# A change to a kernel

A Trainium2 kernel in raw Bass. Each change is traced through the code before it is run; then its result is given, and at the end why.

## The inputs

From the reference program:

~~~python
kernel_name = 'mk_vit_tower_d4_tok_img768_r4_236d19'
~~~

The reference program's inputs, by name, type and shape:

~~~text
x: float32 [16, 3, 96, 96]
L0_tok_W: float32 [768, 192]
L0_tok_b: float32 [192]
L0_attn_w_qkv: float32 [576, 192]
L0_attn_b_qkv: float32 [576]
L0_attn_w_proj: float32 [192, 192]
L0_attn_b_proj: float32 [192]
L0_ffn_w_gate: float32 [192, 16]
L0_ffn_expert_bias: float32 [16]
L0_ffn_wg: float32 [16, 192, 384]
L0_ffn_wu: float32 [16, 192, 384]
L0_ffn_wd: float32 [16, 384, 192]
L0_ffn_swg: float32 [192, 384]
L0_ffn_swu: float32 [192, 384]
L0_ffn_swd: float32 [384, 192]
L1_attn_Wq: float32 [192, 192]
L1_attn_bq: float32 [192]
L1_attn_Wk: float32 [192, 192]
L1_attn_bk: float32 [192]
L1_attn_Wv: float32 [192, 192]
L1_attn_bv: float32 [192]
L1_ffn_wq: float32 [192, 192]
L1_ffn_bq: float32 [192]
L1_ffn_wk: float32 [192, 192]
L1_ffn_bk: float32 [192]
L1_ffn_wv: float32 [192, 192]
L1_ffn_bv: float32 [192]
L1_ffn_wo: float32 [192, 192]
L1_ffn_bo: float32 [192]
L1_ffn_ln1_g: float32 [192]
L1_ffn_ln1_b: float32 [192]
L1_ffn_ln2_g: float32 [192]
L1_ffn_ln2_b: float32 [192]
L1_ffn_fc1_w: float32 [768, 192]
L1_ffn_fc1_b: float32 [768]
L1_ffn_fc2_w: float32 [192, 768]
L1_ffn_fc2_b: float32 [192]
L1_ffn_r_ln_g: float32 [192]
L1_ffn_r_ln_b: float32 [192]
L1_ffn_r_in_w: float32 [128, 192]
L1_ffn_r_in_b: float32 [128]
L1_ffn_r_o1_w: float32 [128, 256]
L1_ffn_r_o1_b: float32 [128]
L1_ffn_r_o2_w: float32 [64, 128]
L1_ffn_r_o2_b: float32 [64]
L1_ffn_r_o3_w: float32 [4, 64]
L1_ffn_r_o3_b: float32 [4]
L1_ffn_lra_down: float32 [3, 64, 192]
L1_ffn_lra_up: float32 [3, 192, 64]
L2_attn_A: float32 [192, 16]
L2_attn_W_delta: float32 [192, 192]
L2_attn_delta_bias: float32 [192]
L2_attn_W_B: float32 [3072, 192]
L2_attn_W_C: float32 [3072, 192]
L2_ffn_Wg: float32 [128, 192]
L2_ffn_e_bias: float32 [128]
L2_ffn_W_gate_up: float32 [128, 192, 928]
L2_ffn_W_down: float32 [128, 464, 192]
L2_ffn_Wsg: float32 [192, 928]
L2_ffn_Wsu: float32 [192, 928]
L2_ffn_Wsd: float32 [928, 192]
L3_attn_W_qkv: float32 [192, 576]
L3_attn_b_qkv: float32 [576]
L3_attn_W_proj: float32 [192, 192]
L3_attn_b_proj: float32 [192]
L3_ffn_gate_w: float32 [192, 16]
L3_ffn_gate_b: float32 [16]
L3_ffn_fc1_w: float32 [16, 192, 384]
L3_ffn_fc1_b: float32 [16, 384]
L3_ffn_ln_w: float32 [16, 384]
L3_ffn_ln_b: float32 [16, 384]
L3_ffn_fc2_w: float32 [16, 384, 192]
L3_ffn_fc2_b: float32 [16, 192]
~~~

## The kernel

This version passes the check below. Parts that the changes do not touch are left out, as marked.

~~~python
from contextlib import ExitStack
import numpy as np
import concourse.bass as bass
from concourse import mybir
F32 = mybir.dt.float32
F32R = mybir.dt.float32r
U32 = mybir.dt.uint32
ALU = mybir.AluOpType
ACT = mybir.ActivationFunctionType
AX = mybir.AxisListType
IMAGES, SEQ, DIM = 16, 36, 192
TOKENS = IMAGES * SEQ
Q = 96
HALF = TOKENS // 2
# ... lines 15 to 21 left out
STATES = 16
SCAN_TILES = 24
# ... lines 24 to 64 left out
        self.nc, self.dram, self.of_layer = nc, dram, []
        self.h = ctx.enter_context(nc.sbuf_tensor("h", [Q, 2, TOKENS], F32))
        self.x_full = ctx.enter_context(nc.sbuf_tensor("xn", [128, 2, TOKENS], F32))
        self.xn = self.x_full[0:Q, :, :]
        self.psum = ctx.enter_context(nc.psum_tensor("bank", [128, 8 * 512], F32))
        self.bank = [self.psum[:, 512 * i:512 * i + 512] for i in range(8)]
        self.loaded = {g: ctx.enter_context(nc.semaphore(f"loaded_{g}")) for g in GROUPS}
        self.zero = ctx.enter_context(nc.sbuf_tensor("zero", [128, ZEROS * DIM], F32))
# ... lines 73 to 85 left out
    def pair(self, i):
        return cols(self.psum[:, 1024 * i:1024 * i + 1024], 2)
    def sem(self, name):
        s = self.nc.alloc_semaphore(name)
        self.of_layer.append(s)
        return s
    def load_table(self, func):
        at = self.table_loads
# ... lines 94 to 99 left out
def cols(ap, n):
    return ap.rearrange("p (n m) -> p n m", n=n)
def spread(ap, axis, n):
    a = ap.unsqueeze(axis)
    shape = list(a.shape)
    shape[axis] = n
    return a.broadcast_to(shape)
def chained(eng, sem):
    count = [0]
    def link(ins):
        count[0] += 1
        ins.then_inc(sem, 1)
        eng.wait_ge(sem, count[0])
    return link
def load_all(T):
    nc = T.nc
    with ExitStack() as ctx:
# ... lines 117 to 120 left out
        block = ctx.enter_context(nc.Block())
        W = cols(T.p["tokW"], PATCH_K)
        @block.sync
        def _(sp):
            sp.dma_start(T.packed["tok"][:, :], T.dram["tok"]).then_inc(T.loaded["tok"], 16)
            sp.dma_start(wtok[:, 0:3, :], T.dram["patches"][:, 0:3, :]).then_inc(patches_in, 16)
            sp.dma_start(wtok[:, 3:6, :], T.dram["patches"][:, 3:6, :]).then_inc(patches_in, 16)
            for g in GROUPS:
                if g != "tok":
                    sp.dma_start(T.packed[g][:, :], T.dram[g]).then_inc(T.loaded[g], 16)
            sp.wait_ge(zero_ready, 1)
            for k, m in MOE.items():
                for r in range(0, m["rows"] // 128, ZEROS):
                    n = min(ZEROS, m["rows"] // 128 - r)
                    sp.dma_start(T.rows[k][128 * r:128 * (r + n), :].rearrange("(p a) d -> p (a d)", p=128),
                                 T.zero[:, 0:n * DIM]).then_inc(T.zeroed, 16)
            sp.wait_ge(T.loaded["const"], 16)
        @block.vector
        def _(dve):
            dve.memset(T.zero[:, :], 0.0).then_inc(zero_ready, 1)
            dve.memset(T.x_full[Q:128, :, :], 0.0)
        @block.tensor
        def _(pe):
            pe.wait_ge(T.loaded["tok"], 16)
            pe.wait_ge(patches_in, 32)
            for u in range(4):
                m, s = u // 2, HALF * (u % 2)
                for k in range(PATCH_K):
                    mm = pe.matmul(T.bank[u][0:Q, 0:HALF], W[:, k, Q * m:Q * m + Q], wtok[:, k, s:s + HALF],
                                   start=(k == 0), stop=(k == PATCH_K - 1))
                mm.then_inc(products, 1)
        @block.scalar
        def _(act):
            for u in range(4):
                m, s = u // 2, HALF * (u % 2)
                act.wait_ge(products, u + 1)
                act.activation(T.h[:, m, s:s + HALF], T.bank[u][0:Q, 0:HALF], ACT.Identity,
                               bias=T.p["tokb"][:, m:m + 1])
def wake(T, bank, n):
    for _ in range(n):
        T.nc.tensor.matmul(bank[:, :], T.p["ones"], T.packed["const"][:, 0:512], start=True, stop=True)
def layer_norm(T, name, x, out, meanwhile=None, on_pool=None, affine=(), func=None):
# ... lines 163 to 179 left out
        block = ctx.enter_context(nc.Block())
        if meanwhile:
            @block.sync
            def _(sp):
                meanwhile(sp)
        if on_pool:
            @block.gpsimd
            def _(pool):
                on_pool(pool)
# ... lines 189 to 249 left out
def linear(T, name, outs, terms, lhsT, rhs, by_act=None, by_dve=None, size=Q, after=None, on_pool=None):
# ... lines 251 to 258 left out
        block = ctx.enter_context(nc.Block())
        @block.tensor
        def _(pe):
            for u, (m, at) in enumerate(units):
                if u >= 8:
                    if on_act[u - 8]:
                        pe.wait_ge(act_took, sum(on_act[:u - 7]))
                    else:
                        pe.wait_ge(dve_took, u - 7 - sum(on_act[:u - 7]))
                for k in range(terms):
                    mm = pe.matmul(T.bank[u % 8][0:sizes[m], 0:HALF], lhsT(m, k), rhs(k, at),
                                   start=(k == 0), stop=(k == terms - 1))
                mm.then_inc(products, 1)
        @block.scalar
        def _(act):
            for u, (m, at) in enumerate(units):
                if on_act[u]:
                    act.wait_ge(products, u + 1)
                    by_act(m, at, T.bank[u % 8][0:sizes[m], 0:HALF]).then_inc(act_took, 1)
        @block.vector
        def _(dve):
            for u, (m, at) in enumerate(units):
                if not on_act[u]:
                    dve.wait_ge(products, u + 1)
                    by_dve(m, at, T.bank[u % 8][0:sizes[m], 0:HALF]).then_inc(dve_took, 1)
        if after or on_pool:
            @block.gpsimd
            def _(pool):
                if on_pool:
                    on_pool(pool)
                if after:
                    for u, (m, at) in enumerate(units):
                        pool.wait_ge(dve_took, u + 1)
                        after(m, at)
def values_by_token(T, name, x, w, v, group, bias=None, clear=None):
    nc = T.nc
    units = TOKENS // group // 2
    with ExitStack() as ctx:
        products = T.sem(f"{name}_products")
        taken = T.sem(f"{name}_taken")
        cleared = T.sem(f"{name}_cleared")
        block = ctx.enter_context(nc.Block())
        if clear is not None:
            @block.gpsimd
            def _(pool):
                pool.memset(clear, 0.0).then_inc(cleared, 1)
        @block.tensor
        def _(pe):
            for u in range(units):
                if u >= 8:
                    pe.wait_ge(taken, u - 7)
                for j in range(2):
                    at = group * (2 * u + j)
                    for c in range(2):
                        mm = pe.matmul(T.bank[u % 8][0:group, DIM * j:DIM * j + DIM], x[:, c, at:at + group], w[:, c, :],
                                       start=(c == 0), stop=(c == 1))
                mm.then_inc(products, 1)
        @block.vector
        def _(dve):
            if clear is not None:
                dve.wait_ge(cleared, 1)
            for u in range(units):
                dve.wait_ge(products, u + 1)
                got = cols(T.bank[u % 8][0:group, 0:2 * DIM], 2)
                if bias is None:
                    dve.tensor_copy(v[:, 2 * u:2 * u + 2, :], got).then_inc(taken, 1)
                else:
                    dve.tensor_tensor(v[:, 2 * u:2 * u + 2, :], got, spread(bias, 1, 2), ALU.add).then_inc(taken, 1)
def wide_attention(T, name, qk, v, softmax_scale, linear_scale, take):
    nc = T.nc
    per = PAIRS // 2
    with ExitStack() as ctx:
# ... lines 331 to 334 left out
        sem = lambda what: T.sem(f"{name}_{what}")
        scored, lowered, exps, probs, turned, turned_in, summed = map(
            sem, ("scored", "lowered", "exps", "probs", "turned", "turned_in", "summed"))
        step = sem("dve_step")
        block = ctx.enter_context(nc.Block())
# ... lines 340 to 392 left out
        def _(act):
            if softmax_scale:
                for g in range(2):
                    part = sm[:, per * g:per * g + per, :]
                    act.wait_ge(lowered, g + 1)
                    act.activation(part, part, ACT.Exp, scale=softmax_scale).then_inc(exps, 1)
                for g in range(2):
                    act.wait_ge(turned, g + 1)
                    act.copy(probs_t[:, per * g:per * g + per, :], cols(T.bank[2 + g][0:PAIR, 0:PAIR * per], per))\
                        .then_inc(turned_in, 1)
def head_attention(T, name, qk, v, vb, att, sparse):
# ... lines 404 to 409 left out
    with ExitStack() as ctx:
        def sb(what, shape, dt=F32):
            return ctx.enter_context(nc.sbuf_tensor(f"{name}_{what}", shape, dt))
        sem = lambda what: T.sem(f"{name}_{what}")
# ... lines 414 to 422 left out
        spread_q, scored, sc_in, lowered, exps, probs, turned, cleared, pt_in, pv, pv_out, mixed, step = map(
            sem, ("spread_q", "scored", "sc_in", "lowered", "exps", "probs", "turned", "cleared", "pt_in", "pv",
                  "pv_out", "mixed", "dve_step"))
        block = ctx.enter_context(nc.Block())
        @block.gpsimd
        def _(pool):
            pool.memset(pt[:, :, :], 0.0).then_inc(cleared, 1)
# ... lines 430 to 565 left out
def biased(T, out, bias, func=ACT.Identity):
    def take(m, at, psum):
        return T.nc.scalar.activation(out[:, m, at], psum, func, bias=bias[:, m:m + 1])
    return take
def layer0_attention(T):
    nc, p = T.nc, T.p
    with ExitStack() as ctx:
# ... lines 573 to 576 left out
        linear(T, "a0_qk_proj", 4, 2, lambda m, k: w[:, k, Q * m:Q * m + Q], lambda k, at: T.x_full[:, k, at],
               by_act=biased(T, qk, p["l0qkvb"]))
# ... lines 579 to 582 left out
        w2 = cols(p["l0proj"], 2)
# ... lines 584 to 596 left out
def layer1_block(T):
    nc, p = T.nc, T.p
    with ExitStack() as outer:
# ... lines 600 to 606 left out
        with ExitStack() as ctx:
            def sb(what, shape):
                return ctx.enter_context(nc.sbuf_tensor(f"b1_{what}", shape, F32))
# ... lines 610 to 619 left out
            linear(T, "b1_rin", 1, 2, lambda m, k: win[:, k, :], lambda k, at: yr[:, k, at],
                   by_act=biased(T, e, p["rinb"], ACT.Gelu), size=128)
            summed = T.sem("b1_summed")
            with nc.Block() as block:
                @block.vector
                def _(dve):
                    ev = e[:, 0, :].rearrange("p (b t) -> p b t", b=IMAGES)
                    dve.tensor_reduce(g[:, :], ev[:, :, 1:SEQ], AX.X, ALU.add).then_inc(summed, 1)
                    dve.wait_ge(summed, 1)
                    dve.tensor_scalar(gb[:, 0, :].rearrange("p (b t) -> p b t", b=IMAGES), spread(g[:, :], 2, SEQ),
                                      1.0 / (SEQ - 1), None, ALU.mult)
            wo1 = cols(p["ro1"], 2)
            linear(T, "b1_ro1", 1, 2, lambda m, k: wo1[:, k, :], lambda k, at: (e if k == 0 else gb)[:, 0, at],
                   by_act=biased(T, h1, p["ro1b"], ACT.Gelu), size=128)
            linear(T, "b1_ro2", 1, 1, lambda m, k: p["ro2"], lambda k, at: h1[:, 0, at],
                   by_act=biased(T, h2, p["ro2b"], ACT.Gelu), size=64)
# ... lines 636 to 640 left out
                def _(dve):
                    for b in range(2):
                        dve.tensor_tensor(bits[:, b, :], lg[:, 2 * b + 1, :], lg[:, 2 * b, :], ALU.is_gt)\
                            .then_inc(chosen, 1)
                    dve.wait_ge(chosen, 2)
                    for b in range(2):
                        dve.memset(bits[:, b, :].rearrange("p (b t) -> p b t", b=IMAGES)[:, :, 0:1], 1.0)
        with ExitStack() as ctx:
            def sb(what, shape):
                return ctx.enter_context(nc.sbuf_tensor(f"b1_{what}", shape, F32))
# ... lines 651 to 659 left out
            linear(T, "b1_wo", 2, 2, lambda m, k: wo[:, k, Q * m:Q * m + Q], lambda k, at: att[:, k, at],
                   by_dve=lambda m, at, psum: nc.vector.scalar_tensor_tensor(
                       res[:, m, at], psum, p["mob"][:, m:m + 1], bits[0:Q, 0, at], ALU.add, ALU.mult),
                   after=add_unit(T, res, x))
        with ExitStack() as ctx:
            def sb(what, shape):
                return ctx.enter_context(nc.sbuf_tensor(f"b1_{what}", shape, F32))
# ... lines 667 to 679 left out
            w1, w2 = cols(T.full["fc1"], 2), cols(p["fc2"], 6)
            linear(T, "b1_fc1", 6, 2, lambda m, k: w1[:, k, 128 * m:128 * m + 128], lambda k, at: xf[:, k, at],
                   by_act=biased(T, mid, p["fc1b"], ACT.Gelu), size=128)
            linear(T, "b1_fc2", 2, 6, lambda m, k: w2[:, k, Q * m:Q * m + Q], lambda k, at: mid[:, k, at],
                   by_dve=lambda m, at, psum: nc.vector.scalar_tensor_tensor(
                       ff[:, m, at], psum, p["fc2b"][:, m:m + 1], bits[0:Q, 1, at], ALU.add, ALU.mult),
                   after=add_unit(T, res, ff))
        with ExitStack() as ctx:
            def sb(what, shape):
                return ctx.enter_context(nc.sbuf_tensor(f"b1_{what}", shape, F32))
            d01 = sb("d01", [128, TOKENS])
            d2 = sb("d2", [64, TOKENS])
            def take_down(m, at, psum):
                out, chosen = ((d01, sel[:, 0, :]), (d2, sel[0:64, 1, :]))[m]
                return nc.vector.tensor_tensor(out[:, at], psum, chosen[:, at], ALU.mult)
            down = cols(p["ldown"], 2)
            linear(T, "b1_down", 2, 2, lambda m, k: down[:, k, 128 * m:min(128 * m + 128, DIM)], lambda k, at: res[:, k, at],
                   by_dve=take_down, size=[128, 64],
                   on_pool=lambda pool: pool.tensor_tensor(T.h[:, :, :], T.h[:, :, :], res[:, :, :], ALU.add))
            linear(T, "b1_up", 2, 2, lambda m, k: (p["lup01"] if k == 0 else p["lup2"])[:, Q * m:Q * m + Q],
                   lambda k, at: (d01 if k == 0 else d2)[:, at],
                   by_dve=lambda m, at, psum: nc.vector.tensor_tensor(T.h[:, m, at], T.h[:, m, at], psum, ALU.add))
def add_unit(T, out, x):
    def add(m, at):
        return T.nc.gpsimd.tensor_tensor(out[:, m, at], out[:, m, at], x[:, m, at], ALU.add)
# ... lines 705 to 784 stand in the diff
                rest = of(t)
                first, last = (t == 2, t == n_tiles - 1) if rest else (t == 0, t == n_tiles - 2)
# ... lines 787 to 797 stand in the diff
                if t + 1 < n_tiles:
                    pe.wait_ge(low, t + 2)
                    pe.wait_ge(b_out, t + 1)
                    project(t + 1, 0, b_made)
# ... lines 802 to 807 stand in the diff
            pe.wait_ge(y_out, 2)
            for s in range(2):
                at = slice(HALF * s, HALF * s + HALF)
                pe.matmul(T.bank[s][0:Q, 0:HALF], p["ident"][:, 0:Q], y_wide[:, at], start=True, stop=True)
                pe.matmul(T.bank[2 + s][0:Q, 0:HALF], p["wide2h"], y_wide[:, at], start=True, stop=False)
                mm = pe.matmul(T.bank[2 + s][0:Q, 0:HALF], p["rest2h"], y_rest[:, at], start=False, stop=True)
                mm.then_inc(y_laid, 1)
# ... lines 815 to 873 stand in the diff
            for s in range(2):
                dve.wait_ge(y_laid, s + 1)
                for c in range(2):
                    at = slice(HALF * s, HALF * s + HALF)
                    dve.tensor_tensor(T.h[:, c, at], T.h[:, c, at], T.bank[2 * c + s][0:Q, 0:HALF], ALU.add)
def experts(T, key):
    nc, m = T.nc, MOE[key]
    K, B, N = m["top"], m["blocks"], m["width"] // m["chunks"]
    C = m["chunks"] * m["shared"]
    with ExitStack() as ctx:
        def sb(what, shape, dt=F32):
            return ctx.enter_context(nc.sbuf_tensor(f"{key}_{what}", shape, dt))
# ... lines 886 to 890 left out
        xt = sb("xt", [TILE, TILES, DIM])
        scattered = [T.sem(f"{key}_scattered{i}") for i in range(2)]
        with ExitStack() as inner:
            first, second = T.dram[f"{key}s1"], T.dram[f"{key}s2"]
            s1 = inner.enter_context(nc.sbuf_tensor(f"{key}_s1", [128, first.shape[1]], F32))
            s2 = inner.enter_context(nc.sbuf_tensor(f"{key}_s2", list(second.shape), F32))
            def meanwhile(sp):
                sp.dma_start(s1[0:Q, :], first).then_inc(shared_in, 16)
                sp.dma_start(s2[:, :], second).then_inc(shared_in, 16)
                sp.wait_ge(T.loaded[f"{key}a"], 16)
                sp.wait_ge(T.zeroed, 16 * sum(-(-x["rows"] // (128 * ZEROS)) for x in MOE.values()))
                sp.wait_ge(shared_in, 32)
# ... lines 903 to 907 left out
def route(T, key, weight, slot, fetch, plan, s1, s2, xt, scattered):
    nc, p, m = T.nc, T.p, MOE[key]
    E, K, B, R, CAP = m["experts"], m["top"], m["blocks"], m["block"], m["cap"]
    N = m["width"] // m["chunks"]
    C = m["chunks"] * m["shared"]
# ... lines 913 to 919 left out
    with ExitStack() as ctx:
        def sb(what, shape, dt=F32):
            return ctx.enter_context(nc.sbuf_tensor(f"{key}_{what}", shape, dt))
        sem = lambda what: T.sem(f"{key}_{what}")
# ... lines 924 to 928 left out
        before = sb("before_tile", [TILE, TILES + 1, E])
# ... lines 930 to 934 left out
        count, over, nblk, first, last = sb("count", [128, 1]), sb("over", [128, TILES]), sb("nblk", [128, 1]), sb("first", [128, 1]), sb("last", [128, 1])
        member, member2 = sb("member", [128, B]), sb("member2", [128, B])
        start_row = sb("start_row", [TILE, E])
        hid = sb("s_hid", [N, C, TOKENS])
        upv = sb("s_up", [N, C, TOKENS]) if not normed else sb("s_xc", [N, C, TOKENS])
        if normed:
            stat_s, eps = sb("s_stat", [N, 2, HALF]), sb("s_eps", [128, 1])
            mean_made, mean_in, centred, squared, var_made, dev_in, inverted, scaled, eps_set = map(
                sem, ("s_mean_made", "s_mean_in", "s_centred", "s_squared", "s_var_made", "s_dev_in", "s_inverted",
                      "s_scaled", "s_eps_set"))
        (x_turned, xt_in, logits_made, scored, soft, masked, located, counted, blocks_known, starts_made, members,
         planned, step, s_made, s_out, s_hidden, s_down, slots_known) = map(
            sem, ("x_turned", "xt_in", "logits_made", "scored", "soft", "masked", "located", "counted", "blocks_known",
                  "starts_made", "members", "planned", "dve_step", "s_made", "s_out", "s_hidden", "s_down",
                  "slots_known"))
# ... lines 950 to 956 stand in the diff
            for g in range(2):
                for j in range(HT):
                    i = HT * g + j
                    for c in range(2):
                        mm = pe.matmul(T.bank[g][0:TILE, E * j:E * j + E], T.xn[:, c, TILE * i:TILE * i + TILE],
                                       w[:, c, :], start=(c == 0), stop=(c == 1))
                mm.then_inc(logits_made, 1)
            for i in range(TILES):
                for c in range(2):
                    mm = pe.transpose(T.bank[5 + i // 2][0:TILE, DIM * (i % 2) + Q * c:DIM * (i % 2) + Q * c + Q],
                                      T.xn[:, c, TILE * i:TILE * i + TILE], p["ident"][0:Q, 0:Q])
# ... lines 968 to 1034 left out
        def _(act):
# ... lines 1036 to 1056 left out
            if normed:
# ... lines 1058 to 1068 left out
                for s in range(2):
                    at = slice(HALF * s, HALF * s + HALF)
                    act.wait_ge(scaled, s + 1)
                    for f in range(C):
                        gain = C * DIM + C + f
                        ins = act.activation(upv[:, f, at], hid[:, f, at], ACT.Identity, scale=s2[:, gain:gain + 1],
                                             bias=s2[:, gain + C:gain + C + 1])
# ... lines 1076 to 1100 left out
        def _(dve):
# ... lines 1102 to 1194 left out
            if normed:
                for s in range(2):
                    dve.wait_ge(dev_in, s + 1)
                    dve.reciprocal(stat_s[:, s, :], stat_s[:, s, :]).then_inc(inverted, 1)
# ... lines 1199 to 1207 left out
def scatter(pool, rows, xt, slot, k, scattered):
    for i in range(TILES):
        pool.indirect_dma_start(rows[:, :], bass.IndirectOffsetOnAxis(ap=slot[:, k, i:i + 1], axis=0),
                                xt[:, i, :], None).then_inc(scattered, 16)
def run_blocks(T, key, rows, plan, xt_rows, slot, scattered):
    nc, p, m = T.nc, T.p, MOE[key]
    B, R, I, C, K, group = m["blocks"], m["block"], m["width"], m["chunks"], m["top"], m["group"]
    N = I // C
    normed = key == "L3"
    w1_d, w2_d = T.dram[f"{key}w1"], T.dram[f"{key}w2"]
    W1, W2 = w1_d.shape[2], w2_d.shape[2]
    EXPERTS = w1_d.shape[0]
    product = [T.bank[2 * j] for j in range(STEP)]
    other = [T.bank[2 * j + 1] for j in range(STEP)]
    with ExitStack() as ctx:
        def sb(what, shape, n=STEP):
# ... lines 1224 to 1230 stand in the diff
            eps = ctx.enter_context(nc.sbuf_tensor(f"{key}_eps", [128, 1], F32))
        loaded = [sem(f"loaded{j}") for j in range(BUFS)]
        stored = [sem(f"stored{j}") for j in range(STEP)]
        turned, xt_in, gate, up, acted, hidden, down, y_in = map(
            sem, ("turned", "xtb_in", "gate", "up", "acted", "hidden", "down", "y_in"))
        means, centred, squared, variances, deviated, inverted, scaled, pool_seen, eps_set = map(
# ... lines 1237 to 1239 left out
        block = ctx.enter_context(nc.Block())
# ... lines 1241 to 1252 left out
        def _(sp):
            sp.sem_inc(down, BUFS)
            def step(r, q, s):
                for j in range(STEP):
                    b = q * STEP + j
                    e = sp.value_load(plan[0:1, bass.ds(b, 1)], min_val=0, max_val=EXPERTS - 1)
                    sp.wait_ge(down, b + 1)
                    sp.dma_start(w1[s + j][0:Q, :], w1_d[bass.ds(e, 1), :, :].rearrange("e p n -> (e p) n"))\
                        .then_inc(loaded[s + j], 16)
                    sp.dma_start(w2[s + j][:, :], w2_d[bass.ds(e, 1), :, :].rearrange("e p n -> (e p) n"))\
                        .then_inc(loaded[s + j], 16)
                    if normed:
                        sp.dma_start(yb2[s + j][:, :], T.dram["L3b2"][bass.ds(e, 1), :]).then_inc(loaded[s + j], 16)
                sp.wait_ge(scattered[0], 16 * (K - 1) * TILES)
                sp.wait_ge(scattered[1], 16 * TILES)
                for j in range(STEP):
                    sp.dma_start(xr[s + j][:, :], rows[bass.ds((q * STEP + j) * R, R), :]).then_inc(loaded[s + j], 16)
            steps_in_use(sp, step)
        @block.tensor
        def _(pe):
# ... lines 1273 to 1275 left out
            pe.wait_ge(padded, STEP + BUFS)
            def step(r, q, s):
                for j in range(STEP):
                    pe.wait_ge(loaded[s + j], r * loads + loads)
# ... lines 1280 to 1294 left out
                if normed:
                    for j in range(STEP):
                        pe.wait_ge(acted, q * STEP + j + 1)
                        for f in range(C):
                            mm = pe.matmul(other[j][0:N, 0:R], p["mean384"], hid[j][:, f, :],
                                           start=(f == 0), stop=(f == C - 1))
                        mm.then_inc(means, 1)
                    for j in range(STEP):
                        pe.wait_ge(squared, q * STEP + j + 1)
                        for f in range(C):
                            mm = pe.matmul(other[j][0:N, R:2 * R], p["mean384"], sq[j][:, f, :],
                                           start=(f == 0), stop=(f == C - 1))
                        mm.then_inc(variances, 1)
# ... lines 1308 to 1314 stand in the diff
                        mm = pe.matmul(product[j][0:R, 0:DIM], act_out[j][:, f, :], w[:, f, :],
                                       start=(f == 0 and not normed), stop=(f == C - 1))
                    mm.then_inc(down, 1)
            steps_in_use(pe, step)
        @block.scalar
        def _(act):
# ... lines 1321 to 1324 left out
            def step(r, q, s):
                for j in range(STEP):
                    act.wait_ge(gate, q * STEP + j + 1)
                    got = cols(product[j][0:N, 0:C * R], C)
                    if not normed:
                        act.activation(hid[j][:, :, :], got, ACT.Silu).then_inc(acted, 1)
                    else:
                        for f in range(C):
                            ins = act.activation(hid[j][:, f, :], got[:, f, :], ACT.Gelu,
                                                 bias=w2[s + j][:, C * DIM + f:C * DIM + f + 1])
                        ins.then_inc(acted, 1)
                if normed:
                    T.load_table(ACT.Sqrt)
                    for j in range(STEP):
                        act.wait_ge(centred, q * STEP + j + 1)
                        act.activation(sq[j][:, :, :], act_out[j][:, :, :], ACT.Square).then_inc(squared, 1)
# ... lines 1341 to 1345 left out
                for j in range(STEP):
                    act.wait_ge(down, q * STEP + j + BUFS + 1)
                    act.wait_ge(stored[j], q * 16 + 16)
                    act.copy(y[j][:, :], product[j][0:R, 0:DIM]).then_inc(y_in, 1)
                    act.wait_ge(y_in, q * STEP + j + STEP + 1)
                    act.dma_start(rows[bass.ds((q * STEP + j) * R, R), :], y[j][:, :]).then_inc(stored[j], 16)
# ... lines 1352 to 1356 left out
        def _(dve):
            if normed:
                dve.memset(eps[:, :], EPS).then_inc(eps_set, 1)
            for j in range(STEP):
                dve.memset(xt[j][Q:128, :, :], 0.0).then_inc(padded, 1)
            for j in range(BUFS):
                dve.memset(w1[j][Q:128, :], 0.0).then_inc(padded, 1)
            def step(r, q, s):
                for j in range(STEP):
                    dve.wait_ge(turned, q * STEP + j + 1)
                    dve.tensor_copy(xt[j][0:Q, :, :], cols(other[j][0:Q, 0:2 * R], 2)).then_inc(xt_in, 1)
# ... lines 1368 to 1386 left out
        def _(pool):
            for k in range(m["early"], K):
                scatter(pool, rows, xt_rows, slot, k, scattered[k == K - 1])
            if normed:
                def step(r, q, s):
                    for j in range(STEP):
                        pool.wait_ge(scaled, q * STEP + j + 1)
                        pool.sem_inc(pool_seen, 1)
                        for f in range(C):
                            gain = C * DIM + C + f
                            ins = pool.tensor_scalar(act_out[j][:, f, :], hid[j][:, f, :], w2[s + j][:, gain:gain + 1],
                                                     w2[s + j][:, gain + C:gain + C + 1], ALU.mult, ALU.add)
                        ins.then_inc(hidden, 1)
                steps_in_use(pool, step)
# ... lines 1401 to 1404 left out
        def sb(what, shape):
            return ctx.enter_context(nc.sbuf_tensor(f"{key}_{what}", shape, F32))
        sem = lambda what: T.sem(f"{key}_{what}")
# ... lines 1408 to 1412 left out
        block = ctx.enter_context(nc.Block())
        @block.gpsimd
        def _(pool):
            for i in range(TILES):
                for k in range(K):
                    pool.indirect_dma_start(got[:, k, i, :], None, rows[0:m["rows"], :],
                                            bass.IndirectOffsetOnAxis(ap=fetch[:, k, i:i + 1], axis=0))\
                        .then_inc(fetched[i], 16)
# ... lines 1421 to 1441 left out
        def _(pe):
            for half in range(2):
                if half:
                    wake(T, T.bank[7], WARM)
                for c in range(2):
                    for j in range(HT):
                        pe.wait_ge(added, K * (HT * half + j + 1))
                        mm = pe.transpose(T.bank[2 * half + c][0:Q, TILE * j:TILE * j + TILE],
                                          acc[:, HT * half + j, Q * c:Q * c + Q], p["ident"][0:TILE, 0:TILE])
                    mm.then_inc(turned, 1)
def layer3_attention(T):
    nc, p = T.nc, T.p
    with ExitStack() as ctx:
        def sb(what, shape):
            return ctx.enter_context(nc.sbuf_tensor(f"a3_{what}", shape, F32))
        qk, v, att = sb("qk", [Q, 4, TOKENS]), sb("v", [128, IMAGES, DIM]), sb("att", [Q, 2, TOKENS])
        w = cols(T.full["aqkv"], 2)
        linear(T, "a3_qk", 4, 2, lambda m, k: w[:, k, Q * m:Q * m + Q], lambda k, at: T.x_full[:, k, at],
               by_act=biased(T, qk, p["aqkvb"]))
# ... lines 1461 to 1463 left out
        w2 = cols(p["aproj"], 2)
# ... lines 1465 to 1473 left out
        block = ctx.enter_context(nc.Block())
        @block.tensor
        def _(pe):
            for i in range(TILES):
                for c in range(2):
                    mm = pe.transpose(T.bank[i // 2][0:TILE, DIM * (i % 2) + Q * c:DIM * (i % 2) + Q * c + Q],
                                      T.h[:, c, TILE * i:TILE * i + TILE], p["ident"][0:Q, 0:Q])
                if i % 2:
                    mm.then_inc(turned, 1)
        @block.vector
        def _(dve):
            for u in range(TILES // 2):
                dve.wait_ge(turned, u + 1)
                dve.tensor_copy(out[:, 2 * u:2 * u + 2, :], cols(T.bank[u][0:TILE, 0:2 * DIM], 2)).then_inc(taken, 1)
        @block.sync
        def _(sp):
            sp.wait_ge(taken, TILES // 2)
            sp.dma_start(T.dram["out"].rearrange("(i p) d -> p i d", p=TILE), out[:, :, :]).then_inc(stored, 16)
            sp.wait_ge(stored, 16)
STAGES = ["tok", "L0a", "L0f", "L1a", "L1f", "L2a", "L2f", "L3a", "L3f"]
def build(nc, dram, stages=STAGES):
    with ExitStack() as ctx:
        T = Tower(nc, ctx, dram)
# ... lines 1497 to 1516 left out
def constants():
    i = np.arange(128)
    pair = np.arange(PAIR) // SEQ
# ... lines 1520 to 1531 left out
def scan_channels():
    d, n = np.zeros((SCAN_TILES, 128), int), np.zeros((SCAN_TILES, 128), int)
    lane = np.arange(128)
    for t in range(SCAN_TILES):
        pair, r = t // 3, t % 3
# ... lines 1537 to 1539 left out
def layout(x):
# ... lines 1541 to 1543 left out
    f.update(tokW=chunks(x["L0_tok_W"], 128), tokb=vec(x["L0_tok_b"]),
             l0qkv=fm(x["L0_attn_w_qkv"].T), l0qkvb=vec(x["L0_attn_b_qkv"]), l0proj=fm(x["L0_attn_w_proj"].T),
             l0projb=vec(x["L0_attn_b_proj"]), L0gate=fm(x["L0_ffn_w_gate"]), L0gateb=rows(x["L0_ffn_expert_bias"], TILE),
             l1q=fm(x["L1_attn_Wq"].T), l1k=fm(x["L1_attn_Wk"].T), l1v=fm(x["L1_attn_Wv"].T),
             l1qkb=vec(x["L1_attn_bq"], x["L1_attn_bk"]), l1vb=rows(x["L1_attn_bv"], PAIR))
    b = {k[7:]: v for k, v in x.items() if k.startswith("L1_ffn_")}
    f.update(mq=fm(b["wq"].T), mk=fm(b["wk"].T), mv=fm(b["wv"].T), mo=fm(b["wo"].T), mqkvb=vec(b["bq"], b["bk"], b["bv"]),
             mob=vec(b["bo"]), ln1=vec(b["ln1_g"], b["ln1_b"]), ln2=vec(b["ln2_g"], b["ln2_b"]),
             rln=vec(b["r_ln_g"], b["r_ln_b"]), fc1=fm(b["fc1_w"].T), fc1b=b["fc1_b"].reshape(6, 128).T,
             fc2=chunks(b["fc2_w"].T, 128), fc2b=vec(b["fc2_b"]), rin=fm(b["r_in_w"].T), rinb=b["r_in_b"][:, None],
             ro1=chunks(b["r_o1_w"].T, 128), ro1b=b["r_o1_b"][:, None], ro2=b["r_o2_w"].T, ro2b=b["r_o2_b"][:, None],
             ro3=b["r_o3_w"].T, ro3b=rows(b["r_o3_b"], 128), ldown=fm(b["lra_down"].reshape(192, DIM).T),
             lup01=b["lra_up"][:2].transpose(0, 2, 1).reshape(128, DIM), lup2=b["lra_up"][2].T)
    A = x["L2_attn_A"]
    wide_and_rest = np.concatenate([np.arange(DIM), np.arange(128, DIM)])
    at_d, at_n = scan_channels()
    i, j, k = np.arange(Q)[:, None], np.arange(128), np.arange(128)[:, None]
    f.update(sD=fm(x["L2_attn_W_delta"].T[:, wide_and_rest]), sDb=x["L2_attn_delta_bias"][wide_and_rest].reshape(2, 128).T,
             sA=A[at_d, at_n].T,
             xsel=np.concatenate([i == j, i + Q == j, i + Q == 128 + j % 64], axis=1),
             restsum=k % 64 == np.arange(64), wide2h=k - Q == np.arange(Q), rest2h=k[:64] + 128 - Q == np.arange(Q),
# ... lines 1565 to 1568 left out
    for g, items in GROUPS.items():
        t = out[g] = np.zeros((128, WIDTHS[g]), np.float32)
        at = 0
        for name, parts, n in items:
            t[0:parts, at:at + n] = f[name]
# ... lines 1574 to 1585 stand in the diff
    out["L0s2"] = second(x["L0_ffn_swd"][None], 128)[0]
    out["L2w1"] = first(x["L2_ffn_W_gate_up"])
    out["L2w2"] = second(x["L2_ffn_W_down"], 116)
    out["L2s1"] = first(np.concatenate([x["L2_ffn_Wsg"], x["L2_ffn_Wsu"]], axis=1)[None])[0]
    out["L2s2"] = second(x["L2_ffn_Wsd"][None], 116)[0]
    out["L3w1"] = first(x["L3_ffn_fc1_w"])
    cols3 = [x[k].reshape(16, 3, 128).transpose(0, 2, 1) for k in ("L3_ffn_fc1_b", "L3_ffn_ln_w", "L3_ffn_ln_b")]
    out["L3w2"] = np.concatenate([second(x["L3_ffn_fc2_w"], 128)] + cols3, axis=2)
    out["L3s1"], out["L3s2"] = out["L3w1"][0], out["L3w2"][0]
    out["L3b2"] = x["L3_ffn_fc2_b"]
    return {k: np.ascontiguousarray(v) for k, v in out.items()}
def kernel(**inputs):
# ... lines 1598 to 1601 left out
    dram = {k: nc.dram_tensor(f"in_{k}", a.shape, F32, kind="ExternalInput").ap() for k, a in arrays.items()}
    dram["out"] = nc.dram_tensor("out_h", (TOKENS, DIM), F32, kind="ExternalOutput").ap()
# ... lines 1604 to 1606 left out
~~~

## The check

Each version is built for the chip and then run in the instruction-level simulator with its race detector on. The run must end, and the outputs must be finite and agree with the reference within bounds. A version can fail by a data race, a semaphore race, a deadlock, NaN or inf, wrong values, a read of memory that it has not written, or a refusal by the build. The simulator fills memory that was never written with NaN and refuses most reads of bytes that still belong to an earlier tile.

## Change 1, to the kernel above

~~~diff
--- before.py
+++ after.py
@@ -705,80 +705,58 @@
     return add
 def selective_scan(T):
     nc, p = T.nc, T.p
-    n_tiles = SCAN_TILES
+    n_tiles, NB, NW = SCAN_TILES, 3, 4
+    WIDE_AT, REST_AT = 2, 3
     with ExitStack() as ctx:
         def sb(what, shape, dt=F32):
             return ctx.enter_context(nc.sbuf_tensor(f"ssm_{what}", shape, dt))
         sem = lambda what: T.sem(f"ssm_{what}")
-        pre, mag, delta, xs = (sb(x, [128, 2, TOKENS]) for x in ("pre", "mag", "delta", "xs"))
+        relu, mag, delta, xs = (sb(x, [128, 2, TOKENS]) for x in ("relu", "mag", "delta", "xs"))
         inv_a = sb("inv_a", [128, n_tiles])
-        wbc = [sb(f"wbc{i}", [128, 4 * 128]) for i in range(3)]
-        w_high = [sb(f"w_high{i}", [128, 4 * 128], F32R) for i in range(2)]
-        w_low = [sb(f"w_low{i}", [128, 4 * 128], F32R) for i in range(2)]
-        x_high, x_low = (sb(x, [128, 2, TOKENS], F32R) for x in ("x_high", "x_low"))
-        decay, bsel, bx, drive, state, out = ([sb(f"{x}{i}", [128, TOKENS]) for i in range(2)]
+        wbc = [sb(f"wbc{i}", [128, 512]) for i in range(NW)]
+        w_high = [sb(f"w_high{i}", [128, 512], F32R) for i in range(NW)]
+        w_low = [sb(f"w_low{i}", [128, 512], F32R) for i in range(NW)]
+        x_high, x_low, x_mixed, x_top = (sb(x, [128, TOKENS], F32R) for x in ("x_high", "x_low", "x_mixed", "x_top"))
+        decay, bsel, bx, drive, state, out = ([sb(f"{x}{i}", [128, TOKENS]) for i in range(NB)]
                                               for x in ("decay", "bsel", "bx", "drive", "state", "out"))
         y_wide, y_rest = sb("y_wide", [128, TOKENS]), sb("y_rest", [64, TOKENS])
-        loaded = [sem(f"loaded{i}") for i in range(3)]
+        loaded = [sem(f"loaded{i}") for i in range(NW)]
+        (laid, pre_made, abs_made, relu_made, soft, delta_made, xs_in, x_split, high, low, b_made, c_made, decayed, b_out,
+         bx_made, driven, reset, scanned, read_out, summed, y_out, y_laid) = map(
+            sem, ("laid", "pre_made", "abs_made", "relu_made", "soft", "delta_made", "xs_in", "x_split", "high", "low",
+                  "b_made", "c_made", "decayed", "b_out", "bx_made", "driven", "reset", "scanned", "read_out", "summed",
+                  "y_out", "y_laid"))
         wd = cols(T.full["sD"], 2)
-        linear(T, "ssm_delta", 2, 2, lambda m, k: wd[:, k, 128 * m:128 * m + 128], lambda k, at: T.x_full[:, k, at],
-               by_act=biased(T, pre, p["sDb"]), size=128)
-        soft, high_x, cleared, laid = sem("soft"), sem("high_x"), sem("cleared"), sem("laid")
-        def load(sp, t):
-            sp.dma_start(wbc[t % 3][0:Q, :], T.dram["wBC"][t, :, :]).then_inc(loaded[t % 3], 16)
-        with nc.Block() as block:
-            @block.tensor
-            def _(pe):
-                for j in range(2):
-                    for s in range(2):
-                        for c in range(j, 2):
-                            mm = pe.matmul(T.bank[4 + 2 * j + s][:, 0:HALF], p["xsel"][:, 128 * (c + j):128 * (c + j) + 128],
-                                           T.xn[:, c, HALF * s:HALF * s + HALF], start=(c == j), stop=(c == 1))
-                    mm.then_inc(laid, 1)
-            @block.scalar
-            def _(act):
-                link = chained(act, soft)
-                link(act.activation(mag[:, :, :], pre[:, :, :], ACT.Abs))
-                link(act.activation(mag[:, :, :], mag[:, :, :], ACT.Exp, scale=-1.0))
-                link(act.activation(mag[:, :, :], mag[:, :, :], ACT.Ln, bias=1.0))
-            @block.vector
-            def _(dve):
-                for j in range(3):
-                    dve.memset(wbc[j][Q:128, :], 0.0).then_inc(cleared, 1)
-                dve.reciprocal(inv_a[:, :], p["sA"])
-                dve.tensor_copy(x_high[:, :, :], T.x_full[:, :, :]).then_inc(high_x, 1)
-                dve.wait_ge(high_x, 1)
-                dve.tensor_tensor(x_low[:, :, :], T.x_full[:, :, :], x_high[:, :, :], ALU.subtract)
-                for j in range(2):
-                    dve.wait_ge(laid, j + 1)
-                    dve.tensor_copy(cols(xs[:, j, :], 2), T.pair(2 + j)[:, :, 0:HALF])
-                dve.wait_ge(soft, 3)
-                dve.scalar_tensor_tensor(delta[:, :, :], pre[:, :, :], 0.0, mag[:, :, :], ALU.max, ALU.add)
-            @block.sync
-            def _(sp):
-                for t in range(3):
-                    load(sp, t)
-        high, low, b_made, c_made, decayed, b_out, bx_made, driven, reset, scanned, read_out, summed, y_out, y_laid = map(
-            sem, ("high", "low", "b_made", "c_made", "decayed", "b_out", "bx_made", "driven", "reset", "scanned", "read_out",
-                  "summed", "y_out", "y_laid"))
         block = ctx.enter_context(nc.Block())
-        B_AT, C_AT, WIDE_AT, REST_AT = 0, 1, 2, 3
         def of(t):
             return int(t % 3 == 2)
         @block.sync
         def _(sp):
-            for t in range(3, n_tiles):
-                sp.wait_ge(low, t - 2)
-                load(sp, t)
+            for t in range(n_tiles):
+                if t >= NW:
+                    sp.wait_ge(low, t - NW + 1)
+                sp.dma_start(wbc[t % NW][:, :], T.dram["wBC"][t, :, :]).then_inc(loaded[t % NW], 16)
         @block.tensor
         def _(pe):
-            def project(t, a, made):
+            for j in range(2):
+                for s in range(2):
+                    for c in range(j, 2):
+                        mm = pe.matmul(T.bank[2 * j + s][:, 0:HALF], p["xsel"][:, 128 * (c + j):128 * (c + j) + 128],
+                                       T.xn[:, c, HALF * s:HALF * s + HALF], start=(c == j), stop=(c == 1))
+                mm.then_inc(laid, 1)
+            for m in range(2):
                 for s in range(2):
                     for k in range(2):
-                        w_at = 128 * (2 * a + k)
-                        for n, (w, x) in enumerate(((w_high, x_high), (w_high, x_low), (w_low, x_high))):
-                            mm = pe.matmul(T.bank[2 * (C_AT if a else B_AT) + s][:, 0:HALF], w[t % 2][:, w_at:w_at + 128],
-                                           x[:, k, HALF * s:HALF * s + HALF], start=(k == 0 and n == 0), stop=(k == 1 and n == 2))
+                        mm = pe.matmul(T.bank[4 + 2 * m + s][:, 0:HALF], wd[:, k, 128 * m:128 * m + 128],
+                                       T.x_full[:, k, HALF * s:HALF * s + HALF], start=(k == 0), stop=(k == 1))
+                mm.then_inc(pre_made, 1)
+            def project(t, a, made):
+                terms = ((w_high, 0, x_high), (w_high, 0, x_low), (w_low, 0, x_high), (w_high, 1, x_mixed), (w_low, 1, x_top))
+                for s in range(2):
+                    for n, (w, k, x) in enumerate(terms):
+                        at = 256 * k + 128 * a
+                        mm = pe.matmul(T.bank[2 * a + s][:, 0:HALF], w[t % NW][:, at:at + 128],
+                                       x[:, HALF * s:HALF * s + HALF], start=(n == 0), stop=(n == len(terms) - 1))
                 mm.then_inc(made, 1)
             def sum_states(t):
                 pe.wait_ge(read_out, t + 1)
@@ -787,11 +765,13 @@
                 for s in range(2):
                     if rest:
                         mm = pe.matmul(T.bank[2 * REST_AT + s][0:64, 0:HALF], p["restsum"],
-                                       out[t % 2][:, HALF * s:HALF * s + HALF], start=first, stop=last)
+                                       out[t % NB][:, HALF * s:HALF * s + HALF], start=first, stop=last)
                     else:
                         mm = pe.matmul(T.bank[2 * WIDE_AT + s][:, 0:HALF], p["ident"],
-                                       out[t % 2][:, HALF * s:HALF * s + HALF], start=first, stop=last)
+                                       out[t % NB][:, HALF * s:HALF * s + HALF], start=first, stop=last)
                 mm.then_inc(summed, 1)
+            pe.wait_ge(xs_in, 2)
+            pe.wait_ge(x_split, 5)
             pe.wait_ge(low, 1)
             project(0, 0, b_made)
             for t in range(n_tiles):
@@ -802,6 +782,9 @@
                 if t:
                     pe.wait_ge(read_out, t)
                 project(t, 1, c_made)
+                if t == 1:
+                    pe.wait_ge(abs_made, 2)
+                    pe.wait_ge(relu_made, 2)
                 if t:
                     sum_states(t - 1)
             sum_states(n_tiles - 1)
@@ -815,59 +798,93 @@
         @block.scalar
         def _(act):
             def split_high(t):
-                act.wait_ge(loaded[t % 3], 16 * (t // 3) + 16)
-                if t >= 2:
-                    act.wait_ge(c_made, t - 1)
-                act.copy(w_high[t % 2][:, :], wbc[t % 3][:, :]).then_inc(high, 1)
-            act.wait_ge(cleared, 3)
+                act.wait_ge(loaded[t % NW], 16 * (t // NW) + 16)
+                if t >= NW:
+                    act.wait_ge(c_made, t - NW + 1)
+                act.copy(w_high[t % NW][:, :], wbc[t % NW][:, :]).then_inc(high, 1)
             split_high(0)
             split_high(1)
+            for m in range(2):
+                act.wait_ge(pre_made, m + 1)
+                act.activation(cols(mag[:, m, :], 2), T.pair(2 + m)[:, :, 0:HALF], ACT.Abs, bias=p["sDb"][:, m:m + 1])\
+                    .then_inc(abs_made, 1)
+            act.wait_ge(abs_made, 2)
+            act.activation(mag[:, :, :], mag[:, :, :], ACT.Exp, scale=-1.0).then_inc(soft, 1)
+            act.wait_ge(soft, 1)
+            act.activation(mag[:, :, :], mag[:, :, :], ACT.Ln, bias=1.0).then_inc(soft, 1)
+            split_high(2)
             for t in range(n_tiles):
-                if t >= 2:
-                    act.wait_ge(scanned, t - 1)
-                act.activation(decay[t % 2][:, :], delta[:, of(t), :], ACT.Exp, scale=p["sA"][:, t:t + 1]).then_inc(decayed, 1)
-                if t >= 2:
-                    act.wait_ge(bx_made, t - 1)
+                if t >= NB:
+                    act.wait_ge(bx_made, t - NB + 1)
                 act.wait_ge(b_made, t + 1)
-                act.activation(cols(bsel[t % 2][:, :], 2), T.pair(B_AT)[:, :, 0:HALF], ACT.Copy, scale=inv_a[:, t:t + 1])\
+                act.activation(cols(bsel[t % NB][:, :], 2), T.pair(0)[:, :, 0:HALF], ACT.Copy, scale=inv_a[:, t:t + 1])\
                     .then_inc(b_out, 1)
-                if t + 2 < n_tiles:
-                    split_high(t + 2)
+                if t == 0:
+                    act.wait_ge(delta_made, 1)
+                if t >= NB:
+                    act.wait_ge(scanned, t - NB + 1)
+                act.activation(decay[t % NB][:, :], delta[:, of(t), :], ACT.Exp, scale=p["sA"][:, t:t + 1]).then_inc(decayed, 1)
+                if t + 3 < n_tiles:
+                    split_high(t + 3)
             act.wait_ge(summed, n_tiles)
             act.copy(cols(y_rest[:, :], 2), T.pair(REST_AT)[0:64, :, 0:HALF]).then_inc(y_out, 1)
         @block.gpsimd
         def _(pool):
             def split_low(t):
                 pool.wait_ge(high, t + 1)
-                pool.tensor_tensor(w_low[t % 2][:, :], wbc[t % 3][:, :], w_high[t % 2][:, :], ALU.subtract).then_inc(low, 1)
+                if t >= NW:
+                    pool.wait_ge(c_made, t - NW + 1)
+                pool.tensor_tensor(w_low[t % NW][:, :], wbc[t % NW][:, :], w_high[t % NW][:, :], ALU.subtract).then_inc(low, 1)
             split_low(0)
             split_low(1)
+            split_low(2)
             for t in range(n_tiles):
-                if t >= 2:
-                    pool.wait_ge(driven, t - 1)
+                if t >= NB:
+                    pool.wait_ge(driven, t - NB + 1)
                 pool.wait_ge(b_out, t + 1)
-                pool.tensor_tensor(bx[t % 2][:, :], bsel[t % 2][:, :], xs[:, of(t), :], ALU.mult).then_inc(bx_made, 1)
-                if t + 2 < n_tiles:
-                    split_low(t + 2)
+                if t == 0:
+                    pool.wait_ge(xs_in, 2)
+                pool.tensor_tensor(bx[t % NB][:, :], bsel[t % NB][:, :], xs[:, of(t), :], ALU.mult).then_inc(bx_made, 1)
+                if t + 3 < n_tiles:
+                    split_low(t + 3)
         @block.vector
         def _(dve):
+            dve.tensor_copy(x_top[64:128, :], T.zero[64:128, 0:TOKENS]).then_inc(x_split, 1)
+            dve.reciprocal(inv_a[:, :], p["sA"])
+            for j in range(2):
+                dve.wait_ge(laid, j + 1)
+                dve.tensor_copy(cols(xs[:, j, :], 2), T.pair(j)[:, :, 0:HALF]).then_inc(xs_in, 1)
+            dve.wait_ge(xs_in, 2)
+            dve.tensor_copy(x_high[:, :], xs[:, 0, :]).then_inc(x_split, 1)
+            dve.tensor_copy(x_mixed[:, :], xs[:, 1, :]).then_inc(x_split, 1)
+            dve.wait_ge(x_split, 3)
+            dve.tensor_tensor(x_low[:, :], xs[:, 0, :], x_high[:, :], ALU.subtract).then_inc(x_split, 1)
+            dve.tensor_copy(x_top[0:64, :], x_mixed[0:64, :])
+            dve.tensor_tensor(x_mixed[64:128, :], xs[64:128, 1, :], x_mixed[64:128, :], ALU.subtract).then_inc(x_split, 1)
+            for m in range(2):
+                dve.wait_ge(pre_made, m + 1)
+                dve.tensor_scalar(cols(relu[:, m, :], 2), T.pair(2 + m)[:, :, 0:HALF], p["sDb"][:, m:m + 1], 0.0, ALU.add, ALU.max)\
+                    .then_inc(relu_made, 1)
+            dve.wait_ge(relu_made, 2)
+            dve.wait_ge(soft, 2)
+            dve.tensor_tensor(delta[:, :, :], relu[:, :, :], mag[:, :, :], ALU.add).then_inc(delta_made, 1)
             for t in range(n_tiles):
-                d, st = decay[t % 2], state[t % 2]
+                d, st = decay[t % NB], state[t % NB]
                 dve.wait_ge(decayed, t + 1)
                 dve.wait_ge(bx_made, t + 1)
-                dve.scalar_tensor_tensor(drive[t % 2][:, :], d[:, :], 1.0, bx[t % 2][:, :], ALU.subtract, ALU.mult)\
+                dve.scalar_tensor_tensor(drive[t % NB][:, :], d[:, :], 1.0, bx[t % NB][:, :], ALU.subtract, ALU.mult)\
                     .then_inc(driven, 1)
                 dve.wait_ge(driven, t + 1)
                 dve.memset(d[:, :].rearrange("p (b t) -> p b t", t=SEQ)[:, :, 0:1], 0.0).then_inc(reset, 1)
                 dve.wait_ge(reset, t + 1)
-                if t >= 2:
-                    dve.wait_ge(read_out, t - 1)
-                dve.tensor_tensor_scan(st[:, :], d[:, :], drive[t % 2][:, :], 0.0, ALU.mult, ALU.add).then_inc(scanned, 1)
+                if t >= NB:
+                    dve.wait_ge(read_out, t - NB + 1)
+                dve.tensor_tensor_scan(st[:, :], d[:, :], drive[t % NB][:, :], 0.0, ALU.mult, ALU.add).then_inc(scanned, 1)
                 dve.wait_ge(scanned, t + 1)
                 dve.wait_ge(c_made, t + 1)
-                if t >= 2:
-                    dve.wait_ge(summed, t - 1)
-                dve.tensor_tensor(cols(out[t % 2][:, :], 2), cols(st[:, :], 2), T.pair(C_AT)[:, :, 0:HALF], ALU.mult)\
+                if t >= NB:
+                    dve.wait_ge(summed, t - NB + 1)
+                dve.tensor_tensor(cols(out[t % NB][:, :], 2), cols(st[:, :], 2), T.pair(1)[:, :, 0:HALF], ALU.mult)\
                     .then_inc(read_out, 1)
             dve.wait_ge(summed, n_tiles)
             dve.tensor_copy(cols(y_wide[:, :], 2), T.pair(WIDE_AT)[:, :, 0:HALF]).then_inc(y_out, 1)
@@ -950,7 +967,7 @@
         block = ctx.enter_context(nc.Block())
         w = cols(p[f"{key}gate"], 2)
         w1 = cols(s1[:, :], 2)
-        w2 = cols(s2[:, 0:C * DIM], C)
+        w2 = cols(s2[0:N, 0:C * DIM], C)
         WIDE = C * N
         @block.tensor
         def _(pe):
@@ -1224,7 +1241,7 @@
             return [ctx.enter_context(nc.sbuf_tensor(f"{key}_{what}{j}", shape, F32)) for j in range(n)]
         sem = lambda what: T.sem(f"{key}_{what}")
         BUFS = SETS * STEP
-        w1, w2, xr, xt, hid, act_out, y = (sb("w1", [128, W1], BUFS), sb("w2", [N, W2], BUFS), sb("xr", [R, DIM], BUFS),
+        w1, w2, xr, xt, hid, act_out, y = (sb("w1", [128, W1], BUFS), sb("w2", [128, W2], BUFS), sb("xr", [R, DIM], BUFS),
                                            sb("xtb", [128, 2, R]), sb("hid", [N, C, R]), sb("act", [N, C, R]), sb("yb", [R, DIM]))
         if normed:
             sq, sd, yb2 = sb("sq", [N, C, R]), sb("sd", [N, R]), sb("b2", [1, DIM], BUFS)
@@ -1308,7 +1325,7 @@
                     wake(T, product[STEP - 1], BRIDGE)
                 for j in range(STEP):
                     pe.wait_ge(hidden, q * STEP + j + 1)
-                    w = cols(w2[s + j][:, 0:C * DIM], C)
+                    w = cols(w2[s + j][0:N, 0:C * DIM], C)
                     if normed:
                         pe.matmul(product[j][0:R, 0:DIM], p["ones"][0:1, 0:R], yb2[s + j][:, :], start=True, stop=False)
                     for f in range(C):
@@ -1574,12 +1591,14 @@
             at += n
     im = x["x"].reshape(IMAGES, 3, 6, 16, 6, 16).transpose(1, 3, 5, 0, 2, 4).reshape(PATCH_K, 128, TOKENS)
     out["patches"] = np.ascontiguousarray(im.transpose(1, 0, 2))
-    bc = np.stack([x["L2_attn_W_B"], x["L2_attn_W_C"]]).reshape(2, DIM, STATES, 2, Q)[:, at_d, at_n]
-    out["wBC"] = bc.transpose(1, 4, 0, 3, 2).reshape(SCAN_TILES, Q, 4 * 128)
+    bc = np.stack([x["L2_attn_W_B"], x["L2_attn_W_C"]]).reshape(2, DIM, STATES, DIM)[:, at_d, at_n]
+    rows_of = np.concatenate([np.arange(128), 128 + np.arange(128) % 64])
+    out["wBC"] = bc[:, :, :, rows_of].reshape(2, SCAN_TILES, 128, 2, 128).transpose(1, 4, 3, 0, 2).reshape(SCAN_TILES, 128, 512)
     def first(w):
         return w.reshape(w.shape[0], 2, Q, w.shape[2]).transpose(0, 2, 1, 3).reshape(w.shape[0], Q, -1)
     def second(w, n):
-        return w.reshape(w.shape[0], -1, n, DIM).transpose(0, 2, 1, 3).reshape(w.shape[0], n, -1)
+        w = w.reshape(w.shape[0], -1, n, DIM).transpose(0, 2, 1, 3).reshape(w.shape[0], n, -1)
+        return np.concatenate([w, np.zeros((w.shape[0], 128 - n, w.shape[2]), w.dtype)], axis=1)
     out["L0w1"] = first(np.concatenate([x["L0_ffn_wg"], x["L0_ffn_wu"]], axis=2))
     out["L0w2"] = second(x["L0_ffn_wd"], 128)
     out["L0s1"] = first(np.concatenate([x["L0_ffn_swg"], x["L0_ffn_swu"]], axis=1)[None])[0]
~~~

### Trace

1. Diff in order.
 - Hunk 1: `n_tiles, NB, NW = SCAN_TILES, 3, 4`; `pre` gives way to `relu`; four weight slots; x operands become [128, 576] F32R; triple work buffers; new semaphores. The separate delta `linear` and preparation block are removed. SP loads all 24 tiles. PE builds xs in banks 0-3 and the delta projection in 4-7; `project` has five terms.
 - Hunks 2-3: `out[t % NB]`, PE waits on `x_split`, `abs_made`, `relu_made`.
 - Hunk 4: ACT, Pool and DVE streams rewritten.
 - Hunks 5-7: `w2`/`s2` are 128 rows, sliced `[0:N]`.
 - Hunk 8: host layouts of `wBC` and `second`.

2. Does the new weight layout match the columns read? The indexed array is [2, 24, 128 lanes, 192]. `rows_of` gives 256 rows: 0..127, then 128..191 twice. After `transpose(1, 4, 3, 0, 2)` the order is tile, row, k, a, lane. Column `256 * k + 128 * a` therefore names (k, a): k=1, a=1 is 384..511. The width is 512, equal to `wbc`, and all 128 rows arrive by DMA, so losing the `cleared` memsets leaves no unwritten rows.

3. Do five terms give the product? `xs[:, 0]` holds x 0..127 (two xsel matrices over c=0,1); `xs[:, 1]` holds 128 + j%64. `x_mixed` is high(x) in rows 0..63 and, after the subtract, low(x) in 64..127. With duplicated weight rows, `(w_high, 1, x_mixed)` yields wh·xh + wh·xl, and `(w_low, 1, x_top)` yields wl·xh, the lower rows of `x_top` being zero. Rows 0..127 use the three usual terms. This equals the old three-way split.

4. Who fills `x_top` and when? Counts on `x_split`: zero copy 1, `x_high` 2, `x_mixed` 3, `x_low` 4, `x_mixed[64:128]` 5. The copy `x_top[0:64]` carries no increment. It stands between increments 4 and 5 on DVE. The Trainium skill (VectorE) says an unheld later op may begin early and that a same-engine dependent read needs a semaphore, so its own inputs matter: `x_mixed[0:64]` is covered by `wait_ge(x_split, 3)`. For its output, the Trainium skill (PSUM page) calls the VectorE queue strict FIFO. The fifth increment belongs to a later op of the same size on that queue, and PE waits for 5. The same form covers `inv_a`: reciprocal, then increments 2..5, PE, `b_made`, ACT. The in-place subtract reads and writes identical addresses, both inputs starting at partition 64; increment 3 covers its old value. The zero source was written in `load_all`; its width depends on ZEROS, on a left-out line.

5. Preparation banks. `laid` 1 and 2 fill pair(0) and pair(1), and DVE reads them into xs with `xs_in`. `project(0, 0)` overwrites banks 0-1 after `wait_ge(xs_in, 2)`. Delta projection fills pair(2), pair(3). Their first overwrite is `sum_states(0)` at t=1, after `wait_ge(abs_made, 2)` and `wait_ge(relu_made, 2)`; the rest banks follow at tile 2. Write-after-read is closed.

6. May two readers meet in one bank? ACT does Abs on `T.pair(2 + m)` after `pre_made` m+1, and DVE does relu on the same pair after the same count. No wait orders the two reads. The Trainium skill on PSUM says ScalarE-read with VectorE-read on the same bank and quadrant raises a collision on the chip. No byte is written in that window, so it is not a conventional data race; a check on ordering of writes has nothing to flag. ACT first awaits tiles 0 and 1 and does two 512-column copies; DVE first does two xs copies and six other 576-column operations. PE makes pair 2, then pair 3. The likely schedule has ACT leave pair(2) while DVE still splits x, but nothing guarantees it. This stays open as a risk.

7. Softplus: relu = max(pre + b, 0), mag = ln(1 + exp(-|pre + b|)). Exp waits `abs_made` 2, Ln waits `soft` 1, DVE waits `soft` 2 and `relu_made` 2, ACT's first decay waits `delta_made`. All values have producers before reads.

8. Weight ring by hand. Tile 4 load waits `low` 1: `split_low(0)` finished, which itself followed `high` 1, so both readers of `wbc[0]` are done. `split_high(4)` waits `loaded[0]` 32 and `c_made` 1; project(0,1) is the last PE read of slot 0. `split_low(4)` waits `high` 5 and `c_made` 1. Last: tile 23, slot 3, waits `low` 20, `c_made` 20, `loaded[3]` 96, the sixth load. Two loads of one slot are never in flight together.

9. Work ring. t=3: bsel waits `bx_made` 1, decay waits `scanned` 1, bx waits `driven` 1, state waits `read_out` 1, out waits `summed` 1; each names tile 0, the former owner. `drive[0]` is rewritten on DVE after it waited `scanned` 1. t=23: each waits 21, tile 20, slot 2. PE bank 0-1 reuse waits `b_out` t+1; banks 2-3 reuse waits `read_out` t.

10. Can it hang? Pool's `split_low(2)` needs `high` 3, after the softplus; that needs only `pre_made`, issued before PE waits on `low`. `delta_made` needs no Pool work. PE t=0 needs `low` 2 and `b_out` 1; ACT gives `b_out` before waiting `delta_made`. Middle, ACT t=10: `split_high(13)` waits `c_made` 10, made at PE t=9 from `low` 11, `b_out` 10 and `read_out` 9, all older. PE t=1 `sum_states(0)` needs `read_out` 1, already required. At t=23, `summed` 24 comes from the tail. No cycle appears.

11. Expert weights. `second` pads 116 rows to 128 with zeros; `w2` and DMA are 128 rows, matmul takes `[0:N]`. For L3, N = 128 and no rows are added, so the concatenation with `cols3` still fits. Bytes per partition do not grow.

12. Space: scan buffers go from 74336 to 98400 bytes, plus 24064. The total cannot be formed from printed lines.

13. Forecast: values, rings and progress hold. The riskiest new written access is `x_top[0:64]`, closed by the fifth `x_split` increment behind it. The remaining doubt is the unordered pair of reads in banks 4-7, possible rather than certain, and without a write. A pass is expected.

Verdict before the run: it passes the check (chance of passing: 70 in 100).

### Result

The version failed with a data race.

~~~text
PsumBankConflict: PSUM bank conflict (core 0): Activation READ(bank) and the earlier DVE READ(bank) both use PSUM bank 4, partitions 0-31, and nothing orders them: the earlier instruction is DVE instruction #301 and engine Activation is only synchronized with DVE instructions through #291.
Prior Instruction I-4521 : DVE TensorScalarPtr wait:S[ssm_pre_made]>=1 out=[dt.float32@ssm_relu_set:[[1152, 128], [1, 576]]] in=[dt.float32@bank_set+2048:[[4096, 128], [512, 2], [1, 288]], dt.float32@par_L2a_set+512:[[1562, 128], [1, 1]], 0] op0=AluOpType.add reverse0=False op1=AluOpType.max reverse1=False apply_transpose=False is_tensor_scalar_addr=False is_scalar_tensor_tensor=False is_tensor_tensor_scan=False negate_second_output=False  update:S[ssm_relu_made]++1
Current Instruction I-4177 : ACT Activation wait:S[ssm_pre_made]>=1 out=[dt.float32@ssm_mag_set:[[1152, 128], [1, 576]]] in=[dt.float32@bank_set+2048:[[4096, 128], [512, 2], [1, 288]], dt.float32@par_L2a_set+512:[[1562, 128], [1, 1]], 1, 0] func=ActivationFunctionType.Abs  update:S[ssm_abs_made]++1
~~~

## Trying a fix

Step 6 left this open. Its unordered pair is DVE I-4521 (relu, #301) and ACT I-4177 (Abs): both read bank 4 behind ssm_pre_made>=1, while ACT is synchronized only through DVE #291. The repair must order each pair(2 + m) read, without a cycle.

~~~diff
--- before.py
+++ after.py
@@ -863,5 +863,5 @@
             dve.tensor_tensor(x_mixed[64:128, :], xs[64:128, 1, :], x_mixed[64:128, :], ALU.subtract).then_inc(x_split, 1)
             for m in range(2):
-                dve.wait_ge(pre_made, m + 1)
+                dve.wait_ge(abs_made, m + 1)
                 dve.tensor_scalar(cols(relu[:, m, :], 2), T.pair(2 + m)[:, :, 0:HALF], p["sDb"][:, m:m + 1], 0.0, ALU.add, ALU.max)\
                     .then_inc(relu_made, 1)
~~~

DVE now reads pair 2 + m only after ACT's Abs on it, and that increment itself follows `pre_made`, so PE's writes stay ordered. ACT needs only loads 0 and 1 and the preparation matmuls to get there, and no DVE work, so no cycle arises. No count or space changes. The closing reads use different pairs. What remains is a hidden second fault, such as a left-out value of ZEROS. Chance of passing: 88 in 100.

The patched version passed the check.

The pass confirms that ordering DVE's read behind ACT's removes the conflict on both pairs; the patched version was not run on a chip. The one changed wait cures the fault without a cycle. It gives up the possible overlap of the two reads of one pair, while reads of different pairs may still overlap. PE's `pe.wait_ge(abs_made, 2)` is now implied by `relu_made` 2 and could go.

## Why change 1 failed

A shared PSUM bank and quadrant needs an order between ScalarE and VectorE even when both only read; the Trainium skill's PSUM page measures `PSUM_COLLISION` and wrong read data when such reads overlap on a chip. Whether these two would overlap there was not run. Before the change, ACT's bias step alone took the delta products out of PSUM, and DVE read `pre` in SBUF.

The trace in hindsight. Step 6 found the exact pair, cited the skill's collision rule, and then dismissed it: "No byte is written in that window, so it is not a conventional data race". It assumed that the checker flags only unordered accesses with a write among them. The printed check names data races without limiting them to pairs with a write, and the cited page covers reads against reads. The two `pre_made` waits were enough to forecast the failure.

Its timing guess, "ACT leave pair(2) while DVE still splits x", did not hold for this run: the message names the DVE read as the earlier one. A likely schedule orders nothing in any case. Step 13 repeated the mistake by treating the conflict as only possible; the order is missing on every schedule.

Step 4's uncounted `x_top[0:64]` copy stands unchanged in the patched version, so the check accepts it. FIFO issue alone does not prove that its write has landed before PE reads; on a chip this was not run.

To carry over. When a change lets ScalarE and VectorE both read one matmul result directly from PSUM, look for a semaphore between the two readers. Waits on the same producer leave them unordered, and unordered accesses to a shared bank and quadrant are a conflict even when both only read, and even at different columns.
